# A change to a kernel

A Trainium2 kernel in raw Bass for eight cores. Each change is traced through the code before it is run; then its result is given, and at the end why.

## The inputs

From the reference program:

~~~python
kernel_name = 'mk_metaformer_d1_conv_nhwc512_r4_8652d1'
~~~

The reference program's inputs, by name, type and shape, before any split over the cores:

~~~text
x: float32 [32, 56, 56, 128]
L0_conv_w1: float32 [1, 1, 128, 64]
L0_conv_g1: float32 [64]
L0_conv_b1: float32 [64]
L0_conv_m1: float32 [64]
L0_conv_v1: float32 [64]
L0_conv_w2: float32 [3, 3, 2, 64]
L0_conv_g2: float32 [64]
L0_conv_b2: float32 [64]
L0_conv_m2: float32 [64]
L0_conv_v2: float32 [64]
L0_conv_w3: float32 [1, 1, 64, 128]
L0_conv_g3: float32 [128]
L0_conv_b3: float32 [128]
L0_conv_m3: float32 [128]
L0_conv_v3: float32 [128]
L0_ffn_Wa: float32 [3, 40, 40]
L0_ffn_ba: float32 [3, 40]
L0_ffn_Ws: float32 [3, 40, 40]
L0_ffn_bs: float32 [3, 40]
~~~

## The kernel

This version passes the check below. Parts that the changes do not touch are left out, as marked.

~~~python
from contextlib import ExitStack
import numpy as np
import concourse.bass as bass
from concourse import mybir
F32 = mybir.dt.float32
BF16 = mybir.dt.bfloat16
ALU = mybir.AluOpType
ACT = mybir.ActivationFunctionType
AX_X = mybir.AxisListType.X
P = 128
CORES = 8
BATCH_ALL, HEIGHT, WIDTH, C = 32, 56, 56, 128
BATCH = BATCH_ALL // CORES
CM = 64
HALF = CM // 2
PAIRS = BATCH // 2
NJ, NQ = 7, 8
NPAIR = (NJ + 1) // 2
NK, NO = 4, 2
RING = HEIGHT // (NK * NO)
GROUPS = PAIRS * RING
NT = NJ * P
NH = NT // NO
WPAD = 2
WROW = NJ * NQ * 2
WSLOT = WPAD + WROW
WLEN = RING * NK * WSLOT + 2 * WPAD
WIN_ROWS = (1, 2, 0, 3)
GE = 40
UNITS = 3
U0 = GE + 1
U1 = GE + 2
FW = 32
FB = UNITS * FW
NB = 3
NOUT = 6
YROWS = 32
YSTEP = 11
NIBBLE = 16
BN_EPS = 0.001
LN1_EPS, LN2_EPS = 1e-6, 1e-5
ROUND = float(2 ** 23)
BIG = float(2 ** 100)
F_NIB, F_HI, F_MID, F_LO, F_ONE, F_OFF = 0, 9, 15, 19, 21, 24
BEHIND = 5
ACT_TILES = 3
BASE_TILES, LAST_TILES, LAST = 1, 5, 4
LAST_FREE = 3
WARM = 6
KEEP_WARM = 5
STEPS = GROUPS + 12
FILLED, DRAINS = 6, 14
N_VAR = 1
N_LN = N_VAR + 4
N_RS = 3
N_FEAT = 17
F_READ = 5
N_POST = 10
K_ID, K_W16, K_IOTA, K_EPS, K_NHALF, K_PART = 0, 128, 176, 192, 206, 207
K_END = K_PART + 3
E_BN = K_END
E_W1 = E_BN + 4 * 4
EARLY = E_W1 + CM
# ... lines 64 to 68 left out
LATE = L_L2 + (2 * NB - 1) * YROWS
def build(nc, x, early, late, out):
    ctx = ExitStack()
    with ctx:
        def sb(name, shape, dt=F32):
            return ctx.enter_context(nc.sbuf_tensor(name, shape, dt))
        def sem(name):
            return ctx.enter_context(nc.semaphore(name))
# ... lines 77 to 84 left out
        l1_sb = late_sb[0:UNITS * U0, L_L1:L_L2].rearrange("p (s n) -> p s n", s=2)
        l2_sb = late_sb[0:UNITS * U1, L_L2:LATE].rearrange("p (b n) -> p b n", n=YROWS)
        warm = sb("warm", [P, 1])
        bn_scale = sb("bn_scale", [P, 4])
# ... lines 89 to 108 left out
        o_sb = sb("o_sb", [P, RING, NJ, C])
        feat = sb("feat", [P, RING, NB * FB], BF16)
        picks = sb("picks", [P, RING, NJ, 2])
        stats = sb("stats", [P, RING, 2, 2 * NPAIR, 3])
# ... lines 113 to 128 left out
        notadd = sb("notadd", [P, NJ])
        ft_sb = sb("ft_sb", [FB, 2, NB * P], BF16)
        h0_sb = sb("h0_sb", [UNITS * U0, 3, 4 * P])
        h1_sb = sb("h1_sb", [UNITS * U1, 5 * P])
        yt_sb = sb("yt_sb", [NB * YROWS, P])
        both = sb("both", [P, NJ, 3, 2])
        ysel = sb("ysel", [P, NJ, 3])
        yclip = sb("yclip", [P, NJ, 3])
        active = sb("active", [P, NJ])
        yround = sb("yround", [P, NJ, 2])
        target = sb("target", [P, NJ, 2])
        hot = sb("hot", [P, NJ, 2, NIBBLE])
        pt = ctx.enter_context(nc.psum_tensor("pt", [P, 1024], F32))
        p3 = ctx.enter_context(nc.psum_tensor("p3", [P, 1024], F32))
        p1 = ctx.enter_context(nc.psum_tensor("p1", [P, 512], F32))
        p2 = ctx.enter_context(nc.psum_tensor("p2", [P, 512], F32))
        ph0 = ctx.enter_context(nc.psum_tensor("ph0", [P, 512], F32))
        pm = ctx.enter_context(nc.psum_tensor("pm", [P, 512], F32))
        ph1 = pm
        pyt = p1[0:NB * YROWS, 0:P]
        py = pt[:, NT:NT + NB * YROWS]
        early_loaded = sem("early_loaded")
        late_loaded = sem("late_loaded")
        warm_ready = sem("warm_ready")
        x_loaded = [sem(f"x_loaded{v}") for v in range(RING)]
        rows_copied = [sem(f"rows_copied{v}") for v in range(RING)]
        out_stored = [sem(f"out_stored{v}") for v in range(RING)]
        bn_folded = sem("bn_folded")
        bn3_psum = sem("bn3_psum")
        setup_steps = sem("setup_steps")
        rings_cleared = sem("rings_cleared")
        stats1_taken = sem("stats1_taken")
# ... lines 161 to 167 left out
        c1_psum = sem("c1_psum")
        win_ready = sem("win_ready")
        c2_psum = sem("c2_psum")
        h2_ready = sem("h2_ready")
        c3_psum = sem("c3_psum")
        yc_ready = sem("yc_ready")
        x1_psum = sem("x1_psum")
        x1_ready = sem("x1_ready")
        feat_steps = sem("feat_steps")
        ft_psum = sem("ft_psum")
# ... lines 178 to 182 left out
        yt_psum = sem("yt_psum")
        yt_ready = sem("yt_ready")
        y_psum = sem("y_psum")
        base_ready = sem("base_ready")
# ... lines 187 to 191 left out
        N_SETUP = CONV3_SETUP + 9 + UNITS + 2
        N_BN = 5
        N_CLEARED = 6
        BN_SCALE1, BN_SCALE2, BN_SCALE3 = 0, 2, 3
        def at(g, count, stage, *part):
            if 0 <= g < count:
                stage(g, *part)
        def base_tiles(g):
            return LAST_TILES if g >= GROUPS - LAST else BASE_TILES
        def feature_rows(g):
            return (p2 if g >= GROUPS - LAST_FREE else ph0)[0:FB, 0:NB * P // 2].bitcast(BF16)
        def layer0_bank(g, c):
            return p3[:, 512:1024] if c == 1 and g >= GROUPS - LAST_FREE else ph0
        with nc.Block() as block:
            @block.sync
            def _(sp):
                def load(g):
                    pair, v = divmod(g, RING)
                    if g >= RING:
                        sp.wait_ge(x1_ready, g - RING + 1)
                    sp.dma_start(x_sb[:, v].rearrange("p j c -> p (j c)"), x[g]).then_inc(x_loaded[v], 16)
                def copy_rows(g):
                    pair, v = divmod(g, RING)
                    sp.wait_ge(win_ready, 2 * g + 2)
                    k = NK * v
                    n = NK - 1 if v == RING - 1 else NK
                    sp.dma_start(win[CM:CM + HALF, :, WSLOT * (k + 1):WSLOT * (k + 1 + n)],
                                 win[HALF:CM, :, WSLOT * k:WSLOT * (k + n)]).then_inc(rows_copied[v], 16)
                    n = 1 if v == 0 else 0
                    sp.dma_start(win[CM + HALF:P, :, WSLOT * (k - 1 + n):WSLOT * (k + NK - 1)],
                                 win[0:HALF, :, WSLOT * (k + n):WSLOT * (k + NK)]).then_inc(rows_copied[v], 16)
                def store(g):
                    pair, v = divmod(g, RING)
                    sp.wait_ge(post_steps, N_POST * (g + 1))
                    sp.dma_start(out[g], o_sb[:, v].rearrange("p j c -> p (j c)")).then_inc(out_stored[v], 16)
                for step in range(STEPS):
                    if step < FILLED:
                        at(step, GROUPS, load)
                        at(step - 4, GROUPS, copy_rows)
                    elif step < DRAINS:
                        at(step, GROUPS, load)
                        at(step - 4, GROUPS, copy_rows)
                        at(step - 11, GROUPS, store)
                    else:
                        at(step - 4, GROUPS, copy_rows)
                        at(step - 11, GROUPS, store)
                for v in range(RING):
                    sp.wait_ge(out_stored[v], 16 * PAIRS)
            @block.tensor
            def _(pe):
                def warm_up(_):
                    for n in range(WARM):
                        nc.tensor.matmul(pm[:].rearrange("p (n c) -> p n c", c=P), ones[:], ones[:, None, :].to_broadcast([P, 4, P]),
                                         start=True, stop=True)
                def keep_warm(_):
                    nc.tensor.matmul(pm[:, 0:2 * P].rearrange("p (n c) -> p n c", c=P), ones[:], ones[:, None, :].to_broadcast([P, 2, P]),
                                     start=True, stop=True)
# ... lines 249 to 251 left out
                def spread_conv3(_):
                    pe.wait_ge(setup_steps, BN3_DIAG)
                    nc.tensor.matmul(p3[:, 0:C], ones[:], diag[:], start=True, stop=True).then_inc(bn3_psum, 1)
                def transpose(g):
                    v = g % RING
                    pe.wait_ge(z_ready, g + 1)
                    pe.wait_ge(z_act_ready, g + 1)
                    if g >= 1:
                        pe.wait_ge(zt_ready, g)
                    shown = g - 8
                    if shown >= 0:
                        pe.wait_ge(post_steps, N_POST * shown + 1)
                    for j in range(NJ):
                        last = nc.tensor.transpose(pt[:, P * j:P * j + P], z_sb[:, v, j], ident)
                    last.then_inc(zt_psum, 1)
                def conv1(g):
                    v = g % RING
                    pe.wait_ge(zt_ready, g + 1)
                    if g >= 1:
                        pe.wait_ge(win_ready, 2 * g)
                    shown = min(g - 7, GROUPS - 1)
                    if shown >= 0:
                        pe.wait_ge(yt_ready, shown + 1)
                    for h in range(2):
                        for o in range(NO):
                            b = NO * h + o
                            last = nc.tensor.matmul(p1[32 * b:32 * b + 32, 0:NH].rearrange("p (j a) -> p j a", j=NJ),
                                                    w1_sb[:, HALF * h:HALF * h + HALF], zt_sb[:, v, :, 64 * o:64 * o + 64],
                                                    start=True, stop=True)
                    last.then_inc(c1_psum, 1)
                def conv2(g, dx):
                    pair, v = divmod(g, RING)
                    if dx == 0:
                        if g == 0:
                            pe.wait_ge(late_loaded, 16)
                        pe.wait_ge(win_ready, 2 * g + 2)
                        if v == 0:
                            pe.wait_ge(rows_copied[v], 32 * (pair + 1))
# ... lines 290 to 297 left out
                            b = NO * o + h
                            last = nc.tensor.matmul(p2[32 * b:32 * b + 32, 0:NH].rearrange("p (k a) -> p k a", k=NK),
                                                    v2_sb[:, h, dx + 1, HALF * o:HALF * o + HALF], rows,
                                                    start=(dx == 0), stop=(dx == -1))
                    if dx == -1:
                        last.then_inc(c2_psum, 1)
                def conv3(g):
                    pe.wait_ge(h2_ready, g + 1)
                    if g == 0:
                        pe.wait_ge(setup_steps, CONV3_SETUP)
                    if g >= 1:
                        pe.wait_ge(x1_ready, g)
                    for o in range(NO):
                        rows = slice(CM * o, CM * o + CM)
                        last = nc.tensor.matmul(p3[:, 512 * o:512 * o + NH], w3_sb[rows], h2_sb[rows], start=True, stop=True)
                    last.then_inc(c3_psum, 1)
                def turn_back(g):
                    pe.wait_ge(yc_ready, g + 1)
                    for j in range(NJ):
                        last = nc.tensor.transpose(p3[:, P * j:P * j + P], yc_sb[:, j], ident)
                    last.then_inc(x1_psum, 1)
                def features(g):
                    v = g % RING
                    pe.wait_ge(feat_steps, N_FEAT * (g + 1))
                    if g == 0:
# ... lines 323 to 326 left out
                    elif g >= 1:
                        pe.wait_ge(h0_ready, 3 * g)
                    for b in range(NB):
                        last = nc.tensor.transpose(feature_rows(g)[:, P * b:P * b + P], feat[:, v, FB * b:FB * b + FB], ident_bf[:])
                    last.then_inc(ft_psum, 1)
                def cols(c):
                    return (0, 2 * P) if c < 2 else (2 * P, P)
                def layer0(g, c):
                    v = g % RING
                    if c == 0:
                        pe.wait_ge(ft_ready, g + 1)
                    if c > 0 and g >= GROUPS - LAST_FREE:
                        if c == 1:
                            pe.wait_ge(x1_ready, GROUPS)
                        else:
                            pe.wait_ge(h0_ready, 3 * g + 1)
# ... lines 343 to 348 left out
                    last.then_inc(h0_psum, 1)
                def layer1(g, c):
                    if c == 0 and g >= 1:
                        pe.wait_ge(h1_ready, 2 * g)
                    if c == 2:
                        pe.wait_ge(h1_ready, 2 * g + 1)
                    pe.wait_ge(h0_ready, 3 * g + c + 1)
                    lo, n = cols(c)
                    first = 2 * P if c == 1 else 0
                    for p in range(2):
                        last = nc.tensor.matmul(ph1[0:UNITS * U1, first:first + n], l1_sb[:, p], h0_sb[:, c, n * p:n * p + n],
                                                start=(p == 0), stop=(p == 1))
                    last.then_inc(h1_psum, 1)
                def layer2(g):
                    v = g % RING
                    pe.wait_ge(h1_ready, 2 * g + 2)
                    if g >= 1:
                        pe.wait_ge(yt_ready, g)
                    newest = min(g + 6, GROUPS - 1)
                    if newest >= 0:
                        pe.wait_ge(win_ready, 2 * (newest + 1))
                    for c, b in ((0, 0), (0, 1), (2, 2), (1, 0), (1, 1)):
                        w = l2_sb[:, 2 * b + (c if b < 2 else 0)]
                        last = nc.tensor.matmul(pyt[YROWS * b:YROWS * (b + 1)], w, h1_sb[:, 2 * P * c + P * (b % 2):2 * P * c + P * (b % 2) + P],
                                                start=(c != 1), stop=(c != 0), skip_group_check=True)
                    last.then_inc(yt_psum, 1)
                def outputs(g):
                    v = g % RING
                    pe.wait_ge(yt_ready, g + 1)
                    if g >= 1:
                        pe.wait_ge(post_steps, N_POST * (g - 1) + 1)
                    t = min(g + 7, GROUPS - 1)
                    if t >= 0:
                        pe.wait_ge(zt_ready, t + 1)
                    nc.tensor.transpose(py, yt_sb[:], ident[0:NB * YROWS, 0:NB * YROWS]).then_inc(y_psum, 1)
                for step in range(STEPS):
                    if step < FILLED:
                        at(step - 2, GROUPS, transpose)
                        at(step - 5, GROUPS, conv2, 0)
                        at(step - 5, GROUPS, conv2, 1)
                        at(step - 3, 1, spread_conv3)
                        at(step - 5, GROUPS, conv2, -1)
                        at(step - 2, KEEP_WARM, keep_warm)
                        at(step - 2, GROUPS, conv1)
                        at(step - 5, GROUPS, conv3)
                    elif step < DRAINS:
                        at(step - 5, GROUPS, conv2, 0)
                        at(step - 6, GROUPS, turn_back)
                        at(step - 8, GROUPS, features)
                        at(step - 9, GROUPS, layer1, 2)
                        at(step - 10, GROUPS, outputs)
                        at(step - 5, GROUPS, conv2, 1)
                        at(step - 8, GROUPS, layer0, 0)
                        at(step - 5, GROUPS, conv2, -1)
                        at(step - 2, GROUPS, transpose)
                        at(step - 8, GROUPS, layer1, 0)
                        at(step - 8, GROUPS, layer0, 1)
                        at(step - 9, GROUPS, layer2)
                        at(step - 2, KEEP_WARM, keep_warm)
                        at(step - 5, GROUPS, conv3)
                        at(step - 2, GROUPS, conv1)
                        at(step - 8, GROUPS, layer0, 2)
                        at(step - 8, GROUPS, layer1, 1)
                    else:
                        at(step - 8, GROUPS, features)
                        at(step - 5, GROUPS, conv2, 0)
                        at(step - 6, GROUPS, turn_back)
                        at(step - 10, GROUPS, outputs)
                        at(step - 9, GROUPS, layer1, 2)
                        at(step - 8, GROUPS, layer0, 0)
                        at(step - 5, GROUPS, conv2, 1)
                        at(step - 2, GROUPS, transpose)
                        at(step - 5, GROUPS, conv2, -1)
                        at(step - 8, GROUPS, layer0, 1)
                        at(step - 9, GROUPS, layer2)
                        at(step - 8, GROUPS, layer1, 0)
                        at(step - 5, GROUPS, conv3)
                        at(step - 2, GROUPS, conv1)
                        at(step - 8, GROUPS, layer0, 2)
                        at(step - 8, GROUPS, layer1, 1)
            @block.scalar
            def _(act):
                act.dma_start(early_sb[:], early).then_inc(early_loaded, 16)
                act.dma_start(late_sb[:], late).then_inc(late_loaded, 16)
                act.wait_ge(warm_ready, 1)
                nc.scalar.activation(warm[:], warm[:], ACT.Sqrt)
                def zt_out(g):
                    v = g % RING
                    act.wait_ge(zt_psum, g + 1)
                    if g >= RING:
                        act.wait_ge(c1_psum, g - RING + 1)
                        act.wait_ge(yc_ready, g - RING + 1)
                    nc.scalar.copy(zt_sb[:, v].rearrange("p j t -> p (j t)"), pt[:, 0:NT]).then_inc(zt_ready, 1)
                def win_out(g, h):
                    v = g % RING
                    if h == 0:
# ... lines 445 to 451 left out
                    dst = win[0:CM, h, WSLOT * NK * v:WSLOT * NK * (v + 1)].rearrange("p (k a) -> p k a", a=WSLOT)[:, :, WPAD:]
                    nc.scalar.activation(dst, p1[block, 0:NH].rearrange("p (a k) -> p k a", k=NK), ACT.Relu,
                                         scale=bn_scale[block, BN_SCALE1 + h:BN_SCALE1 + h + 1],
                                         bias=bn_bias[block, BN_SCALE1 + h:BN_SCALE1 + h + 1]).then_inc(win_ready, 1)
                def h2_out(g):
                    v = g % RING
                    act.wait_ge(c2_psum, g + 1)
                    if g >= 1:
                        act.wait_ge(c3_psum, g)
                    nc.scalar.activation(h2_sb[:].rearrange("p (j a k) -> p j a k", j=NJ, k=NK),
                                         p2[:, 0:NH].rearrange("p (k j a) -> p j a k", k=NK, j=NJ), ACT.Relu,
                                         scale=bn_scale[:, BN_SCALE2:BN_SCALE2 + 1],
                                         bias=bn_bias[:, BN_SCALE2:BN_SCALE2 + 1]).then_inc(h2_ready, 1)
                def normalise_act(g, part):
                    v = g % RING
                    if part == 0:
                        act.wait_ge(rs_steps, N_RS * (g + 1))
                        if g >= RING:
                            act.wait_ge(zt_psum, g - RING + 1)
                    for j in range(1) if part == 0 else range(1, ACT_TILES):
                        last = nc.scalar.activation(z_sb[:, v, j], x_sb[:, v, j], ACT.Identity,
                                                    scale=rs_sb[:, v, 0, j:j + 1], bias=rs_sb[:, v, 1, j:j + 1])
                    if part == 1:
                        last.then_inc(z_act_ready, 1)
                def base_act(g, part):
                    v = g % RING
                    w = (v + BEHIND) % RING
                    if part == 0:
                        act.wait_ge(rs_steps, N_RS * (g + BEHIND + 1))
                        act.wait_ge(feat_steps, N_FEAT * g + F_READ)
                    half = (base_tiles(g) + 1) // 2
                    for j in range(half) if part == 0 else range(half, base_tiles(g)):
                        nc.scalar.activation(o_sb[:, v, j], o_sb[:, v, j], ACT.Identity,
                                             scale=rs_sb[:, w, 2, NJ + j:NJ + j + 1],
                                             bias=rs_sb[:, w, 1, NJ + j:NJ + j + 1]).then_inc(base_act_ready, 1)
                def ft_out(g):
                    v = g % RING
                    act.wait_ge(ft_psum, g + 1)
                    if g >= 2:
                        act.wait_ge(h0_psum, 3 * (g - 1))
                    nc.scalar.copy(ft_sb[:, g % 2], feature_rows(g)).then_inc(ft_ready, 1)
                def h0_out(g, c):
                    v = g % RING
                    n = 4 * P if c < 2 else 2 * P
                    act.wait_ge(h0_psum, 3 * g + c + 1)
                    if g >= 1:
                        act.wait_ge(h1_psum, 3 * (g - 1) + c + 1)
                    nc.scalar.activation(h0_sb[:, c, 0:n], layer0_bank(g, c)[0:UNITS * U0, 0:n], ACT.Relu).then_inc(h0_ready, 1)
                def h1_out(g, part):
                    lo, n = ((0, 4 * P), (4 * P, P))[part]
                    act.wait_ge(h1_psum, 3 * g + 2 + part)
                    if g >= 1:
                        act.wait_ge(yt_psum, g)
                    nc.scalar.activation(h1_sb[:, lo:lo + n], ph1[0:UNITS * U1, 0:n], ACT.Relu).then_inc(h1_ready, 1)
                def yt_out(g):
                    v = g % RING
                    act.wait_ge(yt_psum, g + 1)
                    if g >= 1:
                        act.wait_ge(y_psum, g)
                    nc.scalar.copy(yt_sb[:], pyt).then_inc(yt_ready, 1)
                def roots(n):
                    w = n % RING
                    act.wait_ge(ln_steps, N_LN * n + N_VAR)
                    nc.scalar.activation(std[:], veps[:, w], ACT.Sqrt).then_inc(std_ready, 1)
                for step in range(STEPS):
                    if step < FILLED:
                        at(step - 2, GROUPS, normalise_act, 0)
                        at(step - 2, GROUPS, normalise_act, 1)
                        at(step - 1, GROUPS + BEHIND, roots)
                        at(step - 3, GROUPS, win_out, 0)
                        at(step - 3, GROUPS, win_out, 1)
                        at(step - 2, GROUPS, zt_out)
                        at(step - 5, GROUPS, h2_out)
                    elif step < DRAINS:
                        at(step - 2, GROUPS, normalise_act, 0)
                        at(step - 9, GROUPS, h1_out, 0)
                        at(step - 2, GROUPS, normalise_act, 1)
                        at(step - 8, GROUPS, ft_out)
                        at(step - 3, GROUPS, win_out, 0)
                        at(step - 9, GROUPS, h1_out, 1)
                        at(step - 3, GROUPS, win_out, 1)
                        at(step - 8, GROUPS, h0_out, 0)
                        at(step - 5, GROUPS, h2_out)
                        at(step - 8, GROUPS, base_act, 0)
                        at(step - 8, GROUPS, base_act, 1)
                        at(step - 2, GROUPS, zt_out)
                        at(step - 1, GROUPS + BEHIND, roots)
                        at(step - 9, GROUPS, yt_out)
                        at(step - 8, GROUPS, h0_out, 1)
                        at(step - 8, GROUPS, h0_out, 2)
                    else:
                        at(step - 3, GROUPS, win_out, 0)
                        at(step - 8, GROUPS, base_act, 0)
                        at(step - 8, GROUPS, base_act, 1)
                        at(step - 9, GROUPS, h1_out, 0)
                        at(step - 8, GROUPS, ft_out)
                        at(step - 2, GROUPS, normalise_act, 0)
                        at(step - 2, GROUPS, normalise_act, 1)
                        at(step - 9, GROUPS, h1_out, 1)
                        at(step - 8, GROUPS, h0_out, 0)
                        at(step - 3, GROUPS, win_out, 1)
                        at(step - 5, GROUPS, h2_out)
                        at(step - 2, GROUPS, zt_out)
                        at(step - 1, GROUPS + BEHIND, roots)
                        at(step - 8, GROUPS, h0_out, 1)
                        at(step - 9, GROUPS, yt_out)
                        at(step - 8, GROUPS, h0_out, 2)
            @block.gpsimd
            def _(pool):
                nc.gpsimd.memset(ones[:], 1.0).then_inc(rings_cleared, 1)
                pads = win[:, :, WSLOT:-WSLOT - 2 * WPAD].rearrange("p h (k a) -> p h k a", a=WSLOT)[:, :, :, 0:WPAD]
                nc.gpsimd.memset(pads, 0.0).then_inc(rings_cleared, 1)
                nc.gpsimd.memset(win[:, :, 0:WSLOT], 0.0).then_inc(rings_cleared, 1)
                nc.gpsimd.memset(win[:, :, -WSLOT - 2 * WPAD:], 0.0).then_inc(rings_cleared, 1)
                nc.gpsimd.memset(feat[:], 0.0).then_inc(rings_cleared, 1)
                nc.gpsimd.memset(l0_sb[:], 0.0).then_inc(rings_cleared, 1)
                pool.wait_ge(early_loaded, 16)
                gain, shift, mean, var = (bn_sb[:, n] for n in range(4))
                nc.gpsimd.tensor_scalar(bn_tmp[:], var, 1.0, BN_EPS, ALU.mult, ALU.add).then_inc(bn_folded, 1)
                pool.wait_ge(bn_folded, 1)
# ... lines 572 to 578 left out
                def scales(n):
                    w = n % RING
                    pool.wait_ge(ln_steps, N_LN * (n + 1))
                    nc.gpsimd.tensor_scalar(rs_sb[:, w, 3].rearrange("p (n j) -> p n j", n=2), stats[:, w, :, 0:NJ, 1], -1.0, 1.0,
                                            ALU.mult, ALU.mult).then_inc(rs_steps, 1)
                    nc.gpsimd.tensor_scalar(rs_sb[:, w, 2], rs_sb[:, w, 0], 1.0, 1.0, ALU.mult, ALU.add).then_inc(rs_steps, 1)
                    pool.wait_ge(rs_steps, N_RS * n + 1)
                    nc.gpsimd.tensor_tensor(rs_sb[:, w, 1], rs_sb[:, w, 0], rs_sb[:, w, 3], ALU.mult).then_inc(rs_steps, 1)
# ... lines 587 to 599 left out
                def normalise(g):
                    v = g % RING
                    pool.wait_ge(rs_steps, N_RS * (g + 1))
                    if g >= RING:
                        pool.wait_ge(zt_psum, g - RING + 1)
                    pool.nop(nofuse=True)
                    for j in range(ACT_TILES, NJ):
                        last = nc.gpsimd.tensor_scalar(z_sb[:, v, j], x_sb[:, v, j], rs_sb[:, v, 0, j:j + 1],
                                                       rs_sb[:, v, 1, j:j + 1], ALU.mult, ALU.add)
                    last.then_inc(z_ready, 1)
# ... lines 610 to 623 left out
            def _(dve):
# ... lines 625 to 628 left out
                def fold_conv3(_):
                    dve.wait_ge(bn_folded, N_BN)
                    nc.vector.tensor_scalar(diag[:], ident, bn_scale[:, BN_SCALE3:BN_SCALE3 + 1], None, ALU.mult).then_inc(setup_steps, 1)
                def split_conv3(_):
                    dve.wait_ge(late_loaded, 16)
                    dve.wait_ge(bn3_psum, 1)
                    nc.vector.tensor_tensor(w3_sb[:], w3_raw, p3[:, 0:C], ALU.mult).then_inc(setup_steps, 1)
                def split_layer0(_):
                    k = CONV3_SETUP
# ... lines 638 to 665 left out
                def pair_of(tiles, i):
                    if 2 * i + 1 < NJ:
                        return tiles[:, 2 * i:2 * i + 2].rearrange("p t c -> p c t")
                    return tiles[:, 2 * i, :, None].to_broadcast([P, C, 2])
                def stats1(g, i):
                    pair, v = divmod(g, RING)
                    if i == 0:
                        dve.wait_ge(x_loaded[v], 16 * (pair + 1))
                    last = nc.vector.bn_stats(stats[:, v, 0, 2 * i:2 * i + 2].rearrange("p t s -> p (t s)"), pair_of(x_sb[:, v], i))
                    if i == NPAIR - 1:
                        last.then_inc(stats1_taken, 1)
                def stats2(g, i):
                    v = g % RING
                    if i == 0:
                        dve.wait_ge(x1_ready, g + 1)
                    last = nc.vector.bn_stats(stats[:, (v + BEHIND) % RING, 1, 2 * i:2 * i + 2].rearrange("p t s -> p (t s)"),
                                              pair_of(o_sb[:, v], i))
                    if i == NPAIR - 1:
                        last.then_inc(stats2_taken, 1)
                def moments(n):
                    w = n % RING
                    dve.wait_ge(stats1_taken, min(n, GROUPS - 1) + 1)
                    if n >= BEHIND:
                        dve.wait_ge(stats2_taken, n - BEHIND + 1)
                    if n >= RING:
                        dve.wait_ge(z_ready, n - RING + 1)
                        dve.wait_ge(z_act_ready, n - RING + 1)
                    nc.vector.scalar_tensor_tensor(veps[:, w].rearrange("p (n j) -> p n j", n=2), stats[:, w, :, 0:NJ, 2], 1.0 / C,
                                                   eps.rearrange("p (n j) -> p n j", n=2), ALU.mult, ALU.add).then_inc(ln_steps, 1)
                def inverse(n, part):
                    w = n % RING
                    k = N_LN * n + N_VAR
# ... lines 698 to 713 left out
                def residual(g, part):
                    pair, v = divmod(g, RING)
                    if part == 0:
                        dve.wait_ge(c3_psum, g + 1)
                        for o in range(NO):
                            last = nc.vector.scalar_tensor_tensor(yc_sb[:, :, 64 * o:64 * o + 64],
                                                                  p3[:, 512 * o:512 * o + NH].rearrange("p (j a) -> p j a", j=NJ),
                                                                  bn_bias[:, BN_SCALE3:BN_SCALE3 + 1], zt_sb[:, v, :, 64 * o:64 * o + 64],
                                                                  ALU.add, ALU.add)
                        last.then_inc(yc_ready, 1)
                    else:
                        dve.wait_ge(x1_psum, g + 1)
                        if g >= RING:
                            dve.wait_ge(out_stored[v], 16 * pair)
                        nc.vector.scalar_tensor_tensor(o_sb[:, v].rearrange("p j c -> p (j c)"), p3[:, 0:NT], 0.0,
                                                       x_sb[:, v].rearrange("p j c -> p (j c)"),
                                                       ALU.max, ALU.add).then_inc(x1_ready, 1)
                def features(g, part):
                    v = g % RING
                    w = (v + BEHIND) % RING
# ... lines 734 to 736 left out
                    def spread(ap, n):
                        return ap[:, :, :, None].to_broadcast([P, NJ, ap.shape[2], n])
                    def each(ap, n):
                        return ap[:, :, None].to_broadcast([P, NJ, n])
# ... lines 741 to 769 left out
                    elif part == 4:
                        dve.wait_ge(feat_steps, k + 7)
                        nc.vector.tensor_reduce(best[:], hits[:].rearrange("p t (a n) -> p t a n", n=NIBBLE), AX_X, ALU.min).then_inc(feat_steps, 1)
                        dve.wait_ge(feat_steps, k + 8)
                        nc.vector.tensor_copy(f[:, :, F_MID:F_LO].rearrange("p t (a n) -> p t a n", n=2), spread(rest[:], 2)).then_inc(feat_steps, 1)
# ... lines 775 to 783 left out
                    else:
# ... lines 785 to 788 left out
                        nc.vector.tensor_scalar(f[:, :, F_OFF:F_OFF + 2], m, -1.0, 1.0, ALU.mult, ALU.add).then_inc(feat_steps, 1)
                def post(g, part):
                    v = g % RING
                    k = N_POST * g
# ... lines 793 to 801 left out
                    elif part == 2:
                        dve.wait_ge(post_steps, k + 3)
                        nc.vector.tensor_scalar(yclip[:], ysel[:], 0.0, float(NIBBLE - 1), ALU.max, ALU.min).then_inc(post_steps, 1)
                    elif part == 3:
                        dve.wait_ge(post_steps, k + 4)
# ... lines 807 to 827 left out
                for step in range(STEPS):
                    if step < FILLED:
                        at(step - 3, GROUPS + BEHIND, inverse, 0)
                        at(step - 3, GROUPS + BEHIND, inverse, 1)
                        at(step - 3, GROUPS + BEHIND, inverse, 2)
                        at(step - 3, GROUPS + BEHIND, inverse, 3)
                        at(step - 2, GROUPS, stats1, 1)
                        at(step - 2, GROUPS, stats1, 2)
                        at(step - 2, GROUPS, stats1, 3)
                        at(step - 4, 1, fold_conv3)
                        at(step - 2, GROUPS + BEHIND, moments)
                        at(step - 1, GROUPS, stats1, 0)
                    elif step < DRAINS:
                        at(step - 12, GROUPS, post, 5)
                        at(step - 7, 1, split_layer0)
                        at(step - 3, GROUPS + BEHIND, inverse, 0)
                        at(step - 12, GROUPS, post, 6)
                        at(step - 2, GROUPS, stats1, 1)
                        at(step - 3, GROUPS + BEHIND, inverse, 1)
                        at(step - 12, GROUPS, post, 7)
                        at(step - 3, GROUPS + BEHIND, inverse, 2)
                        at(step - 9, GROUPS, features, 3)
                        at(step - 3, GROUPS + BEHIND, inverse, 3)
                        at(step - 12, GROUPS, post, 8)
                        at(step - 6, 1, split_conv3)
                        at(step - 7, GROUPS, residual, 0)
                        at(step - 9, GROUPS, features, 4)
                        at(step - 9, GROUPS, features, 5)
                        at(step - 9, GROUPS, features, 6)
                        at(step - 2, GROUPS, stats1, 2)
                        at(step - 2, GROUPS, stats1, 3)
                        at(step - 7, GROUPS, residual, 1)
                        at(step - 11, GROUPS, post, 0)
                        at(step - 7, GROUPS, stats2, 0)
                        at(step - 11, GROUPS, post, 1)
                        at(step - 7, GROUPS, stats2, 1)
                        at(step - 11, GROUPS, post, 2)
                        at(step - 7, GROUPS, stats2, 2)
                        at(step - 11, GROUPS, post, 3)
                        at(step - 7, GROUPS, stats2, 3)
                        at(step - 11, GROUPS, post, 4)
                        at(step - 1, GROUPS, stats1, 0)
                        at(step - 2, GROUPS + BEHIND, moments)
                        at(step - 8, GROUPS, features, 0)
                        at(step - 8, GROUPS, features, 1)
                        at(step - 8, GROUPS, features, 2)
                    else:
                        at(step - 9, GROUPS, features, 3)
                        at(step - 3, GROUPS + BEHIND, inverse, 0)
                        at(step - 7, GROUPS, residual, 0)
                        at(step - 9, GROUPS, features, 4)
                        at(step - 3, GROUPS + BEHIND, inverse, 1)
                        at(step - 9, GROUPS, features, 5)
                        at(step - 3, GROUPS + BEHIND, inverse, 2)
                        at(step - 2, GROUPS, stats1, 1)
                        at(step - 9, GROUPS, features, 6)
                        at(step - 3, GROUPS + BEHIND, inverse, 3)
                        at(step - 12, GROUPS, post, 5)
                        at(step - 7, GROUPS, residual, 1)
                        at(step - 12, GROUPS, post, 6)
                        at(step - 12, GROUPS, post, 7)
                        at(step - 12, GROUPS, post, 8)
                        at(step - 11, GROUPS, post, 0)
                        at(step - 2, GROUPS, stats1, 2)
                        at(step - 7, GROUPS, stats2, 0)
                        at(step - 2, GROUPS, stats1, 3)
                        at(step - 1, GROUPS, stats1, 0)
                        at(step - 7, GROUPS, stats2, 1)
                        at(step - 11, GROUPS, post, 1)
                        at(step - 7, GROUPS, stats2, 2)
                        at(step - 11, GROUPS, post, 2)
                        at(step - 7, GROUPS, stats2, 3)
                        at(step - 11, GROUPS, post, 3)
                        at(step - 2, GROUPS + BEHIND, moments)
                        at(step - 11, GROUPS, post, 4)
                        at(step - 8, GROUPS, features, 0)
                        at(step - 8, GROUPS, features, 1)
                        at(step - 8, GROUPS, features, 2)
def _constants():
    k = np.zeros((P, K_END), np.float32)
    k[:, K_ID:K_ID + P] = np.eye(P)
    k[:, K_W16:K_W16 + 48] = np.tile(np.arange(-16, 0), 3)
    k[:, K_IOTA:K_IOTA + 16] = np.arange(1, 17)
    k[:, K_EPS:K_EPS + NJ] = LN1_EPS
    k[:, K_EPS + NJ:K_EPS + 2 * NJ] = LN2_EPS
    k[:, K_NHALF] = -0.5
    for row, part in _feature_parts():
        for t in range(UNITS):
            k[FW * t + row, K_PART + part] = 1.0
    return k
def _feature_parts():
    rows = [(F_NIB + 3 * a + n, n) for a in range(3) for n in range(3)]
    rows += [(F_HI + 3 * a + n, n) for a in range(2) for n in range(3)]
    rows += [(F_MID + 2 * a + n, n) for a in range(2) for n in range(2)]
    rows += [(F_LO + a, 0) for a in range(2)]
    rows += [(F_ONE + n, n) for n in range(3)]
    rows += [(F_OFF + a, 0) for a in range(2)]
    return rows
# ... lines 926 to 943 left out
def _place(inputs):
# ... lines 945 to 947 left out
    for n, part in enumerate("gbmv"):
        p1, p2, p3 = f[part + "1"], f[part + "2"], f[part + "3"]
        bn[:, n, 0] = np.tile(p1[:HALF], 4)
        bn[:, n, 1] = np.tile(p1[HALF:], 4)
        bn[:, n, 2] = np.tile(p2, 2)
        bn[:, n, 3] = p3
    v2 = np.zeros((4, HALF, 2, 3, NO, HALF), np.float32)
    for row in range(4):
# ... lines 956 to 961 left out
    l0 = np.tile(_layer0(W, bias).transpose(2, 0, 1, 3), (UNITS, 1, 1, 1))
    l1 = np.zeros((UNITS, U0, 2, UNITS, U1), np.float32)
    l2 = np.zeros((UNITS, U1, 2 * NB - 1, YROWS), np.float32)
    for p in range(2):
        for t in range(UNITS):
# ... lines 967 to 969 left out
        def head(t, m, row, which):
            l2[t, :GE, m, row] = W[p][2][which]
            l2[t, GE + p, m, row] = bias[p][2][which]
        last = GE - 1
        for j in range(NJ):
            b, t = divmod(j, UNITS)
            row = YSTEP * j - YROWS * b + p
            if b < NB - 1:
                head(t, 2 * b, row, 25)
                head(t, 2 * b + 1, row + 2, 25)
# ... lines 980 to 988 left out
    w3 = np.tile(f["w3"].reshape(CM, C), (NO, 1))
# ... lines 990 to 992 left out
IMAGE_DIMS = (PAIRS, 2, RING, NK, NO, NJ, NQ, C)
GROUP_ORDER = (0, 2, 4, 6, 1, 3, 5, 7)
def _to_groups(images):
    return np.ascontiguousarray(images.reshape(IMAGE_DIMS).transpose(GROUP_ORDER)).reshape(GROUPS, P, NT)
def _from_groups(groups):
    dims = [IMAGE_DIMS[d] for d in GROUP_ORDER]
    return groups.reshape(dims).transpose(np.argsort(GROUP_ORDER)).reshape(BATCH, HEIGHT, WIDTH, C)
def kernel(**inputs):
    import concourse.bacc as bacc
    from concourse.bass_utils import run_bass_kernel_spmd as run
    nc = bacc.Bacc("TRN2", target_bir_lowering=False, num_devices=CORES)
    weights = {f"{n}_dram": a for n, a in _place({n: a for n, a in inputs.items() if n != "x"}).items()}
    x = np.asarray(inputs["x"]).reshape(CORES, BATCH, HEIGHT, WIDTH, C)
    per_core = [{"x_dram": _to_groups(x[core]), **weights} for core in range(CORES)]
    args = [nc.dram_tensor(n, a.shape, mybir.dt.from_np(a.dtype), kind="ExternalInput").ap() for n, a in per_core[0].items()]
    args.append(nc.dram_tensor("out_dram", (GROUPS, P, NT), F32, kind="ExternalOutput").ap())
    build(nc, *args)
    results = run(nc, per_core, core_ids=list(range(CORES))).results
    return np.concatenate([_from_groups(r["out_dram"]) for r in results], axis=0)
~~~

## The check

Each version is built for the chip and then run in the instruction-level simulator with its race detector on. The run must end, and the outputs must be finite and agree with the reference within bounds. A version can fail by a data race, a semaphore race, a deadlock, NaN or inf, wrong values, a read of memory that it has not written, or a refusal by the build. The simulator fills memory that was never written with NaN and refuses most reads of bytes that still belong to an earlier tile.

## Change 1, to the kernel above

~~~diff
--- before.py
+++ after.py
@@ -145,7 +145,7 @@
         ph0 = ctx.enter_context(nc.psum_tensor("ph0", [P, 512], F32))
         pm = ctx.enter_context(nc.psum_tensor("pm", [P, 512], F32))
         ph1 = pm
-        pyt = p1[0:NB * YROWS, 0:P]
+        pyt = p3[0:NB * YROWS, 0:P]
         py = pt[:, NT:NT + NB * YROWS]
         early_loaded = sem("early_loaded")
         late_loaded = sem("late_loaded")
@@ -269,9 +269,6 @@
                     pe.wait_ge(zt_ready, g + 1)
                     if g >= 1:
                         pe.wait_ge(win_ready, 2 * g)
-                    shown = min(g - 7, GROUPS - 1)
-                    if shown >= 0:
-                        pe.wait_ge(yt_ready, shown + 1)
                     for h in range(2):
                         for o in range(NO):
                             b = NO * h + o
@@ -307,6 +304,9 @@
                         pe.wait_ge(setup_steps, CONV3_SETUP)
                     if g >= 1:
                         pe.wait_ge(x1_ready, g)
+                    shown = g - 4
+                    if shown >= 0:
+                        pe.wait_ge(yt_ready, shown + 1)
                     for o in range(NO):
                         rows = slice(CM * o, CM * o + CM)
                         last = nc.tensor.matmul(p3[:, 512 * o:512 * o + NH], w3_sb[rows], h2_sb[rows], start=True, stop=True)
@@ -364,9 +364,8 @@
                     pe.wait_ge(h1_ready, 2 * g + 2)
                     if g >= 1:
                         pe.wait_ge(yt_ready, g)
-                    newest = min(g + 6, GROUPS - 1)
-                    if newest >= 0:
-                        pe.wait_ge(win_ready, 2 * (newest + 1))
+                    newest = min(g + 3, GROUPS - 1)
+                    pe.wait_ge(x1_ready, newest + 1)
                     for c, b in ((0, 0), (0, 1), (2, 2), (1, 0), (1, 1)):
                         w = l2_sb[:, 2 * b + (c if b < 2 else 0)]
                         last = nc.tensor.matmul(pyt[YROWS * b:YROWS * (b + 1)], w, h1_sb[:, 2 * P * c + P * (b % 2):2 * P * c + P * (b % 2) + P],
@@ -391,39 +390,40 @@
                         at(step - 2, KEEP_WARM, keep_warm)
                         at(step - 2, GROUPS, conv1)
                         at(step - 5, GROUPS, conv3)
+                        at(step - 5, GROUPS, turn_back)
                     elif step < DRAINS:
+                        at(step - 8, GROUPS, features)
+                        at(step - 10, GROUPS, outputs)
+                        at(step - 9, GROUPS, layer1, 2)
+                        at(step - 2, GROUPS, transpose)
+                        at(step - 8, GROUPS, layer0, 0)
                         at(step - 5, GROUPS, conv2, 0)
-                        at(step - 6, GROUPS, turn_back)
-                        at(step - 8, GROUPS, features)
-                        at(step - 9, GROUPS, layer1, 2)
-                        at(step - 10, GROUPS, outputs)
                         at(step - 5, GROUPS, conv2, 1)
-                        at(step - 8, GROUPS, layer0, 0)
                         at(step - 5, GROUPS, conv2, -1)
-                        at(step - 2, GROUPS, transpose)
-                        at(step - 8, GROUPS, layer1, 0)
-                        at(step - 8, GROUPS, layer0, 1)
                         at(step - 9, GROUPS, layer2)
                         at(step - 2, KEEP_WARM, keep_warm)
+                        at(step - 2, GROUPS, conv1)
                         at(step - 5, GROUPS, conv3)
-                        at(step - 2, GROUPS, conv1)
+                        at(step - 8, GROUPS, layer0, 1)
+                        at(step - 8, GROUPS, layer1, 0)
+                        at(step - 5, GROUPS, turn_back)
                         at(step - 8, GROUPS, layer0, 2)
                         at(step - 8, GROUPS, layer1, 1)
                     else:
                         at(step - 8, GROUPS, features)
-                        at(step - 5, GROUPS, conv2, 0)
-                        at(step - 6, GROUPS, turn_back)
                         at(step - 10, GROUPS, outputs)
                         at(step - 9, GROUPS, layer1, 2)
+                        at(step - 2, GROUPS, transpose)
                         at(step - 8, GROUPS, layer0, 0)
+                        at(step - 5, GROUPS, conv2, 0)
                         at(step - 5, GROUPS, conv2, 1)
-                        at(step - 2, GROUPS, transpose)
                         at(step - 5, GROUPS, conv2, -1)
+                        at(step - 9, GROUPS, layer2)
+                        at(step - 2, GROUPS, conv1)
+                        at(step - 5, GROUPS, conv3)
                         at(step - 8, GROUPS, layer0, 1)
-                        at(step - 9, GROUPS, layer2)
                         at(step - 8, GROUPS, layer1, 0)
-                        at(step - 5, GROUPS, conv3)
-                        at(step - 2, GROUPS, conv1)
+                        at(step - 5, GROUPS, turn_back)
                         at(step - 8, GROUPS, layer0, 2)
                         at(step - 8, GROUPS, layer1, 1)
             @block.scalar
@@ -515,47 +515,47 @@
                     nc.scalar.activation(std[:], veps[:, w], ACT.Sqrt).then_inc(std_ready, 1)
                 for step in range(STEPS):
                     if step < FILLED:
-                        at(step - 2, GROUPS, normalise_act, 0)
-                        at(step - 2, GROUPS, normalise_act, 1)
                         at(step - 1, GROUPS + BEHIND, roots)
-                        at(step - 3, GROUPS, win_out, 0)
-                        at(step - 3, GROUPS, win_out, 1)
                         at(step - 2, GROUPS, zt_out)
+                        at(step - 1, GROUPS, normalise_act, 0)
+                        at(step - 1, GROUPS, normalise_act, 1)
+                        at(step - 2, GROUPS, win_out, 0)
+                        at(step - 2, GROUPS, win_out, 1)
                         at(step - 5, GROUPS, h2_out)
                     elif step < DRAINS:
-                        at(step - 2, GROUPS, normalise_act, 0)
-                        at(step - 9, GROUPS, h1_out, 0)
-                        at(step - 2, GROUPS, normalise_act, 1)
                         at(step - 8, GROUPS, ft_out)
-                        at(step - 3, GROUPS, win_out, 0)
                         at(step - 9, GROUPS, h1_out, 1)
-                        at(step - 3, GROUPS, win_out, 1)
+                        at(step - 2, GROUPS, zt_out)
                         at(step - 8, GROUPS, h0_out, 0)
+                        at(step - 1, GROUPS + BEHIND, roots)
+                        at(step - 9, GROUPS, base_act, 0)
+                        at(step - 9, GROUPS, base_act, 1)
+                        at(step - 1, GROUPS, normalise_act, 0)
                         at(step - 5, GROUPS, h2_out)
-                        at(step - 8, GROUPS, base_act, 0)
-                        at(step - 8, GROUPS, base_act, 1)
-                        at(step - 2, GROUPS, zt_out)
-                        at(step - 1, GROUPS + BEHIND, roots)
+                        at(step - 1, GROUPS, normalise_act, 1)
                         at(step - 9, GROUPS, yt_out)
+                        at(step - 2, GROUPS, win_out, 0)
+                        at(step - 2, GROUPS, win_out, 1)
                         at(step - 8, GROUPS, h0_out, 1)
                         at(step - 8, GROUPS, h0_out, 2)
+                        at(step - 8, GROUPS, h1_out, 0)
                     else:
-                        at(step - 3, GROUPS, win_out, 0)
-                        at(step - 8, GROUPS, base_act, 0)
-                        at(step - 8, GROUPS, base_act, 1)
-                        at(step - 9, GROUPS, h1_out, 0)
                         at(step - 8, GROUPS, ft_out)
-                        at(step - 2, GROUPS, normalise_act, 0)
-                        at(step - 2, GROUPS, normalise_act, 1)
                         at(step - 9, GROUPS, h1_out, 1)
+                        at(step - 2, GROUPS, zt_out)
                         at(step - 8, GROUPS, h0_out, 0)
-                        at(step - 3, GROUPS, win_out, 1)
+                        at(step - 1, GROUPS + BEHIND, roots)
+                        at(step - 9, GROUPS, base_act, 0)
+                        at(step - 9, GROUPS, base_act, 1)
+                        at(step - 1, GROUPS, normalise_act, 0)
                         at(step - 5, GROUPS, h2_out)
-                        at(step - 2, GROUPS, zt_out)
-                        at(step - 1, GROUPS + BEHIND, roots)
+                        at(step - 1, GROUPS, normalise_act, 1)
+                        at(step - 9, GROUPS, yt_out)
+                        at(step - 2, GROUPS, win_out, 0)
+                        at(step - 2, GROUPS, win_out, 1)
                         at(step - 8, GROUPS, h0_out, 1)
-                        at(step - 9, GROUPS, yt_out)
                         at(step - 8, GROUPS, h0_out, 2)
+                        at(step - 8, GROUPS, h1_out, 0)
             @block.gpsimd
             def _(pool):
                 nc.gpsimd.memset(ones[:], 1.0).then_inc(rings_cleared, 1)
@@ -872,34 +872,34 @@
                         at(step - 8, GROUPS, features, 1)
                         at(step - 8, GROUPS, features, 2)
                     else:
+                        at(step - 12, GROUPS, post, 5)
+                        at(step - 3, GROUPS + BEHIND, inverse, 0)
+                        at(step - 12, GROUPS, post, 6)
+                        at(step - 2, GROUPS, stats1, 1)
+                        at(step - 3, GROUPS + BEHIND, inverse, 1)
+                        at(step - 12, GROUPS, post, 7)
+                        at(step - 3, GROUPS + BEHIND, inverse, 2)
                         at(step - 9, GROUPS, features, 3)
-                        at(step - 3, GROUPS + BEHIND, inverse, 0)
+                        at(step - 3, GROUPS + BEHIND, inverse, 3)
+                        at(step - 12, GROUPS, post, 8)
                         at(step - 7, GROUPS, residual, 0)
                         at(step - 9, GROUPS, features, 4)
-                        at(step - 3, GROUPS + BEHIND, inverse, 1)
                         at(step - 9, GROUPS, features, 5)
-                        at(step - 3, GROUPS + BEHIND, inverse, 2)
-                        at(step - 2, GROUPS, stats1, 1)
                         at(step - 9, GROUPS, features, 6)
-                        at(step - 3, GROUPS + BEHIND, inverse, 3)
-                        at(step - 12, GROUPS, post, 5)
+                        at(step - 2, GROUPS, stats1, 2)
+                        at(step - 2, GROUPS, stats1, 3)
                         at(step - 7, GROUPS, residual, 1)
-                        at(step - 12, GROUPS, post, 6)
-                        at(step - 12, GROUPS, post, 7)
-                        at(step - 12, GROUPS, post, 8)
                         at(step - 11, GROUPS, post, 0)
-                        at(step - 2, GROUPS, stats1, 2)
                         at(step - 7, GROUPS, stats2, 0)
-                        at(step - 2, GROUPS, stats1, 3)
+                        at(step - 11, GROUPS, post, 1)
+                        at(step - 7, GROUPS, stats2, 1)
+                        at(step - 11, GROUPS, post, 2)
+                        at(step - 7, GROUPS, stats2, 2)
+                        at(step - 11, GROUPS, post, 3)
+                        at(step - 7, GROUPS, stats2, 3)
+                        at(step - 11, GROUPS, post, 4)
                         at(step - 1, GROUPS, stats1, 0)
-                        at(step - 7, GROUPS, stats2, 1)
-                        at(step - 11, GROUPS, post, 1)
-                        at(step - 7, GROUPS, stats2, 2)
-                        at(step - 11, GROUPS, post, 2)
-                        at(step - 7, GROUPS, stats2, 3)
-                        at(step - 11, GROUPS, post, 3)
                         at(step - 2, GROUPS + BEHIND, moments)
-                        at(step - 11, GROUPS, post, 4)
                         at(step - 8, GROUPS, features, 0)
                         at(step - 8, GROUPS, features, 1)
                         at(step - 8, GROUPS, features, 2)
~~~

### Trace

**Step 1. The hunks in order.**
- `pyt` moves from `p1` to `p3[0:96, 0:128]`, which is bank 0 of the two-bank `p3`.
- `conv1` loses its wait on `yt_ready`.
- `conv3` gains a `yt_ready` wait for group g-4.
- `layer2` swaps its `win_ready` wait for `x1_ready` of `min(g + 3, 13)`.
- The PE schedule is reordered, and `turn_back` moves from step-6 to step-5, the filling branch included.
- The ACT schedule is reordered. `normalise_act` moves to step-1, `win_out` to step-2, `base_act` to step-9, and `h1_out` part 0 to step-8.
- The DVE draining branch takes the middle branch's order, without the split calls.

**Step 2. Constants and trip ranges.** RING = 56/8 = 7, PAIRS = 2, GROUPS = 14 and STEPS = 26. Does any stage lose a group at a branch border? `turn_back` runs g=0 at step 5 and g=1 at step 6. `normalise_act` runs g=0 at step 1 and g=13 at step 14. `win_out` runs g=0 at step 2, and `h1_out` part 0 runs g=0 at step 8. `base_act` runs g=0 at step 9 and g=13 at step 22. The offsets agree across branches, so nothing is skipped or doubled.

**Step 3. Bank 0 of `p3`: may `layer2` write while `residual` still reads?** At PE step s, `layer2` has g = s-9. The last `p3` work issued before it is `turn_back(s-6)`, from step s-1, and its reader is `residual(s-6, 1)`. `newest = g + 3 = s-6`, so `pe.wait_ge(x1_ready, newest + 1)` waits for exactly that reader. At step 9 g=0 needs 4 increments, and `turn_back(3)` ran at step 8. For g >= 10 the count is 14, the last. This is closed for DVE against PE.

**Step 4. Does the next `conv3` overwrite `pyt` before `yt_out` reads it?** `conv3(s-5)` has `shown = g - 4 = s-9`, the group `layer2` has just written, and it waits `yt_ready` s-8. The Trainium skill's PSUM page makes any two engines in one bank and quadrant a collision, so ACT reading bank 0 must also avoid DVE. `residual(s-6)` finished before `layer2`, and `residual(s-5)` starts after `conv3`. Both sides are ordered.

**Step 5. Late `layer0` in `p3`.** `layer0_bank(g, 1)` for g >= 11 is `p3[:, 512:1024]`, bank 1, while `pyt` lies in bank 0. `layer0(11, 1)` waits `x1_ready` 14, and `turn_back(13)` is at step 18, before step 19. There is no conflict. For successive groups, `layer1(g, 1)` has waited `h0_ready` 3g+2, so bank 1 has been read.

**Step 6. Accumulation flags.** `layer2` runs with start on (0,0), (0,1) and (2,2), in quadrants 0, 1 and 2, then (1,0) and (1,1) accumulate. The PSUM page clears bits per bank and quadrant. Each start is in its own quadrant, and no other start falls in between. `conv3` later starts afresh. The shape [96, 128] and the start partitions 0, 32 and 64 are unchanged from the old `pyt`.

**Step 7. What `p1` loses.** Only `conv1` writes it now and `win_out` reads it. `conv1` keeps `pe.wait_ge(win_ready, 2 * g)`, so both halves of the previous group have been read. The removed `yt_ready` wait protected only `pyt`.

**Step 8. Deadlock at the fill.** `turn_back(0)` at PE step 5 waits `residual(0, 0)`, at DVE step 7. Does DVE reach it?
- DVE step 6 needs `inverse(3)`, and `roots(3)` is first in ACT step 4. `split_conv3` needs `spread_conv3` from PE step 3.
- ACT step 4 then holds `normalise_act(3)`, fed by `inverse(3)`, and `win_out(2)`, fed by `conv1(2)` at PE step 4.
- DVE step 7 needs `roots(4)`, first in ACT step 5, then c3_psum 1.
- `h2_out(0)` stands after `win_out(3)`, and `conv1(3)` precedes `conv3(0)` on PE.
No cycle appears. The body of `split_layer0` is partly left out.

**Step 9. Deadlock in a middle step s.** Let D be DVE step s+1 and D2 step s+2.
- `features(s-8)` on PE needs D's feature parts; `residual(s-6, 0)`, before parts 4 to 6, needs `conv3(s-6)` from PE step s-1.
- `outputs(s-10)` needs `yt_out(s-10)` and `zt_out(s-3)`, both from ACT step s-1, and `post(s-11, 0)` from DVE step s, the one before D.
- `layer1(s-9, 2)` needs `h1_out(s-9, 0)`, now at the end of ACT step s-1.
- `transpose(s-2)` needs `post(s-10, 0)` in D, after `residual(s-6, 1)`. `turn_back(s-6)` and `outputs(s-10)` are already issued, and `normalise_act(s-2)` is in ACT step s-1.
- `layer2(s-9)` needs `h1_out(s-9, 1)`, second on ACT.
- `conv1(s-2)` needs `zt_out(s-2)`, third on ACT.

**Step 10. The tight part: `conv3(s-5)` needs `h2_out(s-5)`, which stands behind `roots(s-1)` and `normalise_act(s-1, 0)`.** `roots(s-1)` needs `moments(s-1)` in D, after `stats2(s-6)`, which needs no later PE work. `normalise_act(s-1, 0)` needs `inverse(s-1)` early in D2, before `residual(s-5, 0)`. In D2 the earlier `stats1(s, 1)` needs `load(s)`, gated by `x1_ready` s-6, met earlier. `conv3` also needs `yt_out(s-9)`, after `normalise_act` part 1; its `layer2` precedes. `turn_back(s-5)` then waits for `residual(s-5, 0)` in D2, whose `conv3(s-5)` stands earlier on PE. `inverse`, `features`, `post`, `base_pool` and the Pool loop are partly left out.

**Step 11. The tail of step s.** `h0_out(s-8, 1)` stands behind `win_out(s-2)`, whose `conv1` was issued. `layer0(s-8, 2)` and `layer1(s-8, 1)` follow. `h1_out(s-8, 0)` is last, waiting `h1_psum` 3g+2 and `yt_psum` g, that is `layer2(s-9)`. So `h1_sb` is free before it is rewritten.

**Step 12. Moved ACT work on rings.** `normalise_act` keeps its `rs_steps` and `zt_psum` waits. `base_act(g)` still waits `rs_steps` and feature reads. Its consumer waits lie in left-out `post` lines, but `post(g, 5)` runs at DVE step g+12, after ACT step g+9 in the plan. `win_out`'s slot waits are left out; before `win_out(s-2)`, ACT has passed `h2_out(s-5)`, so `conv2` through g-3 is complete, later than either reader of the slot seven groups back.

**Step 13. `std`, `yt_sb`, `pm`, `pt`.** `roots(n)` waits `N_LN * n + N_VAR`, which includes all of `inverse(n-1)`, so `std` is free. `yt_out` waits `y_psum` g. `layer1` keeps both `h1_ready` waits on `pm`, and `keep_warm` ends at step 6. `outputs(s-10)` precedes `transpose(s-2)` and waits `zt_ready` s-2, so `pt` has been read; `transpose` waits for the `post` read of `py`.

**Step 14. Draining DVE.** Its order equals the middle's, so step 9 applies through step 25. SP's `copy_rows` and `store` need only earlier work.

**Step 15. Weighing.** No fault was found. The riskiest new access is `layer2` writing `pyt` in `p3` bank 0 between two users, closed by `pe.wait_ge(x1_ready, newest + 1)` before it and by `conv3`'s `pe.wait_ge(yt_ready, shown + 1)` after it. The remaining doubt is a wait in left-out Pool or `post` lines that closes a cycle with the earlier `normalise_act`. The forecast is a pass.

Verdict before the run: it passes the check (chance of passing: 86 in 100).

### Result

The version passed the check. It also gave the right result on a Trainium2 chip.

## Why change 1 passed

A near version deadlocked:

~~~text
DeadlockException: Deadlock detected!
simulate(): machine quiescent with 36 timeline(s) still parked — deadlock:
  core 0 I-108: parked on SemWait { wait: SyncWait { sync_type: semaphore, id: 157, ant_name: Some("post_steps"), wait_mode: sem_ge_imm, wait_value: Some(30), wait_reg: None }, receive_overhead_ns: 0 }
  core 0 I-1567: parked on SemWait { wait: SyncWait { sync_type: semaphore, id: 132, ant_name: Some("rs_steps"), wait_mode: sem_ge_imm, wait_value: Some(36), wait_reg: None }, receive_overhead_ns: 4 }
[cut]
~~~

From that version to this one (the hunks that bear on the fault; 4 others are left out):

~~~diff
--- before.py
+++ after.py
@@ -874,32 +873,32 @@
                         at(step - 8, GROUPS, features, 2)
                     else:
+                        at(step - 12, GROUPS, post, 5)
+                        at(step - 3, GROUPS + BEHIND, inverse, 0)
+                        at(step - 12, GROUPS, post, 6)
+                        at(step - 2, GROUPS, stats1, 1)
+                        at(step - 3, GROUPS + BEHIND, inverse, 1)
+                        at(step - 12, GROUPS, post, 7)
+                        at(step - 3, GROUPS + BEHIND, inverse, 2)
                         at(step - 9, GROUPS, features, 3)
-                        at(step - 3, GROUPS + BEHIND, inverse, 0)
+                        at(step - 3, GROUPS + BEHIND, inverse, 3)
+                        at(step - 12, GROUPS, post, 8)
                         at(step - 7, GROUPS, residual, 0)
                         at(step - 9, GROUPS, features, 4)
-                        at(step - 3, GROUPS + BEHIND, inverse, 1)
                         at(step - 9, GROUPS, features, 5)
-                        at(step - 3, GROUPS + BEHIND, inverse, 2)
-                        at(step - 2, GROUPS, stats1, 1)
                         at(step - 9, GROUPS, features, 6)
-                        at(step - 3, GROUPS + BEHIND, inverse, 3)
-                        at(step - 12, GROUPS, post, 5)
+                        at(step - 2, GROUPS, stats1, 2)
+                        at(step - 2, GROUPS, stats1, 3)
                         at(step - 7, GROUPS, residual, 1)
-                        at(step - 12, GROUPS, post, 6)
-                        at(step - 12, GROUPS, post, 7)
-                        at(step - 12, GROUPS, post, 8)
                         at(step - 11, GROUPS, post, 0)
-                        at(step - 2, GROUPS, stats1, 2)
                         at(step - 7, GROUPS, stats2, 0)
-                        at(step - 2, GROUPS, stats1, 3)
+                        at(step - 11, GROUPS, post, 1)
+                        at(step - 7, GROUPS, stats2, 1)
+                        at(step - 11, GROUPS, post, 2)
+                        at(step - 7, GROUPS, stats2, 2)
+                        at(step - 11, GROUPS, post, 3)
+                        at(step - 7, GROUPS, stats2, 3)
+                        at(step - 11, GROUPS, post, 4)
                         at(step - 1, GROUPS, stats1, 0)
-                        at(step - 7, GROUPS, stats2, 1)
-                        at(step - 11, GROUPS, post, 1)
-                        at(step - 7, GROUPS, stats2, 2)
-                        at(step - 11, GROUPS, post, 2)
-                        at(step - 7, GROUPS, stats2, 3)
-                        at(step - 11, GROUPS, post, 3)
                         at(step - 2, GROUPS + BEHIND, moments)
-                        at(step - 11, GROUPS, post, 4)
                         at(step - 8, GROUPS, features, 0)
                         at(step - 8, GROUPS, features, 1)
~~~

The easiest place to break it was the DVE order in the draining branch, because `normalise_act` now runs at `step - 1`, ahead of `h2_out` on ACT. At ACT step 12, `normalise_act(11, 0)` waits `rs_steps` 3 × 12 = 36, and `h2_out(7)` stands behind it. Pool's `scales(11)` supplies that count only after `pool.wait_ge(ln_steps, N_LN * (n + 1))`, so all of `inverse(11)` is needed.

DVE step 14 is the first draining step and holds `inverse(11)` and `residual(7, 0)`. The near version put `residual(7, 0)` after `inverse` part 0 but before parts 1 to 3. `residual(7, 0)` waits for `conv3(7)`, which waits for `h2_out(7)`: a cycle.

Its message fits. One wait is `rs_steps` 36, likely that of `normalise_act(11, 0)`. The other is `post_steps` 30, likely `store(2)`, whose last increments come from `post(2, 8)`, also in DVE step 14. The message does not name the engines.

This version puts `at(step - 3, GROUPS + BEHIND, inverse, 3)` before `at(step - 7, GROUPS, residual, 0)`, as the middle branch already did. The rule comes from the code: DVE issues in the written order, and a blocked wait holds what follows. The original kernel's old drain order was safe from this cycle because `normalise_act` ran at `step - 2`, whose `inverse` belonged to the DVE step before the one with the `residual` that needs the `h2_out` behind it.

The trace in hindsight. The forecast was right. Step 10 decided it: `normalise_act(s-1, 0)` needs `inverse(s-1)` in DVE step s+2 before `residual(s-5, 0)`. Step 14 names only step 9, but its finding that the draining order equals the middle's carries step 10 there too.

Step 14 is false in "`copy_rows` and `store` need only earlier work". `store(s-11)` waits for `post(s-11, 8)`, which stands in DVE step s+1; at SP step 13 `store(2)` needs 30 from DVE step 14. No cycle follows from it here.

The result settles the doubt about a cycle through left-out Pool and `post` lines for this version. Steps 8, 10 and 12 rested partly on left-out lines.

To carry over. When a stage on one engine is moved a step earlier and ahead of another stage, check in every schedule branch that its producer's last part is issued before any instruction that waits on the stage now behind it.
